# A change to a kernel

A Trainium2 kernel in raw Bass. Each change is traced through the code before it is run; then its result is given, and at the end why.

## The inputs

From the reference program:

~~~python
kernel_name = 'mk_adaln_attn_ffn_d1_seqx_r4_091a1c'
~~~

The reference program's inputs, by name, type and shape:

~~~text
x: float32 [32, 64, 1024]
itok_B_8_3872: int32 [32]
itok_B_0_15: int32 [32]
L0_cond_log_dt: float32 [64]
L0_cond_C: float32 [64, 64, 2]
L0_cond_log_A_real: float32 [64, 64]
L0_cond_A_imag: float32 [64, 64]
L0_cond_D: float32 [64]
L0_attn_Wq: float32 [1024, 1024]
L0_attn_Wk: float32 [256, 1024]
L0_attn_Wv: float32 [256, 1024]
L0_attn_Wo: float32 [1024, 1024]
L0_cond2_weights: float32 [16, 64, 64]
L0_ffn_W_base: float32 [1024, 1024]
L0_ffn_gate_W: float32 [8, 1024]
L0_ffn_A: float32 [8, 8, 1024]
L0_ffn_B: float32 [8, 1024, 8]
~~~

## The kernel

This version passes the check below. Parts that the changes do not touch are left out, as marked.

~~~python
from contextlib import ExitStack
import concourse.bass as bass
import numpy as np
from concourse import mybir
F32 = mybir.dt.float32
F32R = mybir.dt.float32r
I32 = mybir.dt.int32
U32 = mybir.dt.uint32
ALU = mybir.AluOpType
ACT = mybir.ActivationFunctionType
AX_X = mybir.AxisListType.X
P = 128
NB, S, L = 32, 64, 1024
TOK = NB * S
NJ = L // P
NMODE = 64
HD, NKV, REP = 32, 8, 4
NG = NKV // 4
NQT = NG * REP
NPAIR = NB // 2
NE, RANK = 8, 8
NPROJ = NE + NE * RANK
NBASE = NPROJ + L
JOINT = [(0, 256), (256, 676), (676, NBASE)]
NCOND = 16
SCALING = 2.0
HB = 32
HGRP = 8
NHG = S // HGRP
HALF = P // 2
GP = HGRP // 2
KROW = P - 1 + L
ROUND = 12582912.0
SIN_SCALE = 6.283184
TWO_PI = 2.0 * np.pi
def _short(v, bits):
    m, e = np.frexp(v)
    return float(np.ldexp(np.round(m * 2.0 ** bits), int(e) - bits))
PI_A = 6.28125
PI_B = _short(TWO_PI - PI_A, 11)
PI_C = float(TWO_PI - PI_A - PI_B)
CONSTS = {}
def _layout(*fields):
    at = 0
    for name, n in fields:
        CONSTS[name] = (at, n)
        at += n
    return at
NCONST = _layout(("ident", P), ("cos", S), ("sin", S), ("causal", S), ("pos", NJ), ("step", HB),
# ... lines 50 to 52 left out
    def put(name, v):
        at, n = CONSTS[name]
        t[:, at:at + n] = v
# ... lines 56 to 75 left out
def across(ap, n):
    return ap.unsqueeze(1).to_broadcast([ap.shape[0], n, ap.shape[1]])
def along(ap, n):
    return ap.unsqueeze(2).to_broadcast([ap.shape[0], ap.shape[1], n])
def build(nc, x_conv, x_nat, lens, cond, modes, d_skip,
          w_qk, w_v, w_o, w_cond, w_ffn, w_b, consts, out):
    ctx = ExitStack()
    with ctx:
        def sb(name, shape, dt=F32, stack=ctx):
            return stack.enter_context(nc.sbuf_tensor(name, shape, dt))
        def signal(name):
            return ctx.enter_context(nc.semaphore(name))
        def signals(name, ring):
            return [signal(f"{name}{i}") for i in range(ring)]
        kpad = nc.dram_tensor("kpad", [S, KROW + 1], F32, kind="Internal")
        k_dram = nc.dram_tensor("k_rows", [NG, P, TOK], F32, kind="Internal").ap()
        q_dram = nc.dram_tensor("q_rows", [NB, P, NQT, S], F32, kind="Internal").ap()
        v_dram = nc.dram_tensor("v_rows", [TOK, NKV * HD], F32, kind="Internal").ap()
        x1_dram = nc.dram_tensor("x1_scratch", [TOK, L], F32, kind="Internal").ap()
        ps = ctx.enter_context(nc.psum_tensor("ps", [P, 8, 512], F32))
        cst = sb("cst", [P, NCONST])
        def C(name):
            at, n = CONSTS[name]
            return cst[:, at:at + n]
        s12 = ExitStack()
        y = [sb(f"y_{n}", [P, NJ, NB, S], F32R, s12) for n in ("hi", "lo")]
        WR = 3
        W_FIRST = 6
        wraw = sb("wraw", [P, WR, NJ * P], F32, s12)
        wsp = [sb(f"w12_{n}", [P, WR, NJ * P], F32R, s12) for n in ("hi", "lo")]
        s1 = ExitStack()
        TR = 3
        toep = sb("toep", [P, TR, L + HALF], F32, s1)
        XH, XR = 2, 2
# ... lines 110 to 118 left out
        GC = HGRP * HB
# ... lines 120 to 126 left out
        RR = 2
        rot = sb("rot", [P, RR, 512], F32, s2)
        rc = sb("rc", [P, RR, 512], F32, s2)
        SR = 3
# ... lines 131 to 133 left out
        VR = 4
        vc = sb("vc", [P, VR, 2, 2, 4 * HD], F32, s2)
        CR = 3
# ... lines 137 to 143 left out
        used = {}
        def fill(stack, name, upto):
            n = upto - sum(used.get(stack, []))
            take(stack, name, [P, n])
        def take(stack, name, shape, dt=F32):
            used.setdefault(stack, []).append(int(np.prod(shape[1:])))
            return sb(name, shape, dt, stack)
        Y_END = 2 * NJ * NB * S
        W_PART = WR * NJ * P
        ROPE_AT = Y_END + 3 * W_PART
        Q_AT = ROPE_AT + (2 * RR + SR) * 512
        QTOK = TOK // 4
        y_cols = [p[:].rearrange("p j b s -> p j (b s)") for p in y]
        def wo(part, t):
            return y_cols[part][:, 2 * (t % 4):2 * (t % 4) + 2, t // 4 * QTOK:(t // 4 + 1) * QTOK]
        over = ExitStack()
# ... lines 160 to 162 left out
        def wo_raw(t):
            return raw_cols[:, 2 * (t % 4):2 * (t % 4) + 2, t // 4 * QTOK:(t // 4 + 1) * QTOK]
        def ot(part, i):
            return y_cols[part][:, 2 * (i % 2):2 * (i % 2) + 2, 2 * QTOK:3 * QTOK]
        s3 = ExitStack()
        def spare(name, part, j, shape):
            fill(s3, f"before_{name}", (part * NJ + j) * 4 * QTOK + 2 * QTOK)
            return take(s3, name, shape)
        xr = [spare(f"xr_{n}", 0, 4 + n, [P, L]) for n in range(3)]
        craw = spare("craw", 0, 7, [P, NPAIR, S])
        pr = spare("pr", 1, 4, [P, 2, 512])
        x1_first = spare("x1_0", 1, 5, [P, L])
        mix = [spare(f"mix_{n}", 1, 6 + n, [P, NPAIR // 2, P]) for n in range(2)]
        pt = take(s3, "pt", [P, 1024])
        q_1 = take(s3, "q_1", [P, 2, NQT, S])
        q_sb = (q_0, q_1)
        s3.close()
        s4 = ExitStack()
        x1_late = [take(s4, f"x1_{n}", [P, L]) for n in (2, 3)]
        xf_late = take(s4, "xf_1", [P, 2, NJ, P], F32R)
        WB_EARLY = 6
        wb_late = [take(s4, f"wb_{t}", [P, 2, NBASE], F32R) for t in range(WB_EARLY, NJ)]
        fill(s4, "rest_of_y_hi", Y_END // 2)
        NH = NE * RANK
# ... lines 187 to 192 left out
        hw = take(s4, "hw", [P, 2, NH])
        ht = take(s4, "ht", [2 * NH, P], F32R)
        fill(s4, "rest_of_y_lo", Y_END)
        xf = [take(s4, "xf_0", [P, 2, NJ, P], F32R), xf_late]
        WB_FREE = 4
        wb = [take(s4, f"wb_{t}", [P, 2, NBASE], F32R) for t in range(WB_FREE)]
        x1 = [x1_first, take(s4, "x1_1", [P, L])] + x1_late
# ... lines 200 to 211 left out
        ld_cond, ld_cmix = signal("ld_cond"), signal("ld_cmix")
# ... lines 213 to 230 left out
            "pe_conv", "v_mask", "a_yhi", "g_ylo")]
        a_whi, g_wlo, pe_unit = [signal(n) for n in (
            "a_whi", "g_wlo", "pe_unit")]
        pe_v, a_v = signal("pe_v"), signal("a_v")
        pe_m, v_rot, v_rcos, g_rsin, g_rsum = [signal(n) for n in (
            "pe_m", "v_rot", "v_rcos", "g_rsin", "g_rsum")]
        g_zero3, a_w3, v_w3, g_w3 = [signal(n) for n in (
            "g_zero3", "a_w3", "v_w3", "g_w3")]
        pe_s, v_sc, v_max, g_sub, a_exp, v_sum, v_rec, g_prob = [signal(n) for n in (
            "pe_s", "v_sc", "v_max", "g_sub", "a_exp", "v_sum", "v_rec", "g_prob")]
        v_pt, pe_o, a_othi, v_otlo, pe_y, a_pr, g_x1 = [signal(n) for n in (
            "v_pt", "pe_o", "a_othi", "v_otlo", "pe_y", "a_pr", "g_x1")]
        a_p4, g_p4, a_w4, v_w4 = [signal(n) for n in (
            "a_p4", "g_p4", "a_w4", "v_w4")]
        pe_mix, a_xfhi, v_xflo = [signal(n) for n in (
            "pe_mix", "a_xfhi", "v_xflo")]
        pe_f, v_gate, a_gate, v_h, pe_ht, a_hthi, v_htlo, pe_out, v_out = [signal(n) for n in (
            "pe_f", "v_gate", "a_gate", "v_h", "pe_ht", "a_hthi", "v_htlo", "pe_out", "v_out")]
        a_mix, v_causal = signal("a_mix"), signal("v_causal")
        v_wts, v_base = signal("v_wts"), signal("v_base")
        def bank(n):
            return ps[:, n, :]
        PASSES = ((0, 0), (0, 1), (1, 0))
        names64 = ("dt", "ar", "rho", "rho32", "th", "k", "r", "vr", "v32", "e1", "tanh", "sh", "ch",
                   "cm1", "nr", "ni", "den", "t0", "t1", "t2", "gr", "gi", "cr", "ci")
        def M(name):
            return t64[:, names64.index(name), :]
        LOGDT, LOGA, AIM, CRE, CIM = (prm[:, i, :] for i in range(5))
        def load_parameters(sp):
            for half in (slice(0, NMODE), slice(NMODE, P)):
                sp.dma_start(prm[half, :, :], modes).then_inc(ld_prm, 16)
            sp.dma_start(cst[:], consts).then_inc(ld_cst, 16)
            load_x_conv(sp, 0)
            sp.wait_ge(g_zero, 2)
            sp.dma_start(kpad.ap()[:, 0:P - 1], zeros).then_inc(st_zero, 16)
            skip = d_skip.rearrange("(a g u k) -> k a g u", a=1, u=2, k=GP)
            for k in range(GP):
                sp.dma_start(d_at[k * HB:k * HB + 1, :, :], skip[k], allow_slow_non_contiguous=True).then_inc(ld_d, 16)
            sp.dma_start(len_i[:], lens.partition_broadcast(P)).then_inc(ld_len, 16)
        def decay_rates(act):
            act.wait_ge(ld_prm, 16 * 2)
            act.activation(M("dt"), LOGDT, ACT.Exp).then_inc(a_set, 1)
            act.activation(M("ar"), LOGA, ACT.Exp).then_inc(a_set, 1)
            act.wait_ge(v_rho, 1)
            act.activation(M("e1"), M("rho"), ACT.Exp).then_inc(a_set, 1)
            act.activation(M("tanh"), M("rho"), ACT.Tanh, scale=0.5).then_inc(a_set, 1)
        def magnitudes(act, g):
            for i in range(2):
                act.wait_ge(g_mag, 2 * g + i + 1)
                act.activation(mg[:, i, :], mg[:, i, :], ACT.Exp).then_inc(a_mag, 1)
        def sines(act, g):
            act.wait_ge(v_round, 3 * (g + 1))
            for i in range(3):
                act.activation(rn[:, i, :], rn[:, i, :], ACT.Sin, scale=-SIN_SCALE,
                                          bias=C("off_rad")[:, i:i + 1]).then_inc(a_sin, 1)
        def first_magnitudes_and_sines(act):
            magnitudes(act, 0)
            act.wait_ge(v_ang, 1)
            act.wait_ge(ld_cst, 16)
            act.activation(M("sh"), M("r"), ACT.Sin, scale=0.5).then_inc(a_set, 1)
            act.activation(M("ch"), M("r"), ACT.Sin, scale=0.4999998, bias=C("half_pi")).then_inc(a_set, 1)
            sines(act, 0)
        def exponents(gp, g):
            if 2 * g > 0:
                gp.wait_ge(v_tab, 2 * g)
            hs = slice(g * HGRP, (g + 1) * HGRP)
            for i, r in enumerate(("rho32", "rho")):
                gp.tensor_tensor(mg[:, i, :].rearrange("p (h s) -> p h s", s=HB), along(M(r)[:, hs], HB),
                                            across(C("step"), HGRP), ALU.mult).then_inc(g_mag, 1)
        def first_exponents(gp):
            gp.memset(zeros, 0.0).then_inc(g_zero, 1)
            gp.memset(d_at[:], 0.0).then_inc(g_zero, 1)
            gp.wait_ge(ld_cst, 16)
            gp.wait_ge(v_rho, 1)
            exponents(gp, 0)
        def chain(v, ins):
            ins.then_inc(v_set, 1)
            chain.n += 1
            if chain.n > 0:
                v.wait_ge(v_set, chain.n)
        chain.n = 0
        def phase_rates(v):
# ... lines 313 to 324 left out
            chain(v, v.tensor_scalar(M("t1"), M("t0"), ROUND, None, ALU.subtract))
            v.scalar_tensor_tensor(M("v32"), M("vr"), float(HB), M("t1"), ALU.mult, ALU.subtract).then_inc(v_ang, 1)
            v.wait_ge(v_ang, 1)
        def phases(v, g):
            hs = slice(g * HGRP, (g + 1) * HGRP)
            for i, r in enumerate(("v32", "vr")):
                v.tensor_tensor(ph[:, i, :].rearrange("p (h s) -> p h s", s=HB), along(M(r)[:, hs], HB),
                                          across(C("step"), HGRP), ALU.mult).then_inc(v_ph, 1)
            v.wait_ge(v_ph, 5 * g + 2)
            for i, part in enumerate((0, 0, 1)):
                v.tensor_scalar(rn[:, i, :], ph[:, part, :], C("off")[:, i:i + 1], ROUND, ALU.add, ALU.add).then_inc(v_ph, 1)
            v.wait_ge(v_ph, 5 * g + 5)
            for i, part in enumerate((0, 0, 1)):
                v.scalar_tensor_tensor(rn[:, i, :], rn[:, i, :], ROUND, ph[:, part, :],
                                                    ALU.subtract, ALU.subtract).then_inc(v_round, 1)
        def first_tables(v):
            v.wait_ge(ld_cst, 16)
# ... lines 342 to 367 left out
        def tables(v, g):
            hs = slice(g * HGRP, (g + 1) * HGRP)
            v.wait_ge(a_sin, 3 * (g + 1))
            for i, c in enumerate(("cr", "ci")):
                w = rn[:, i, :].rearrange("p (h s) -> p h s", s=HB)
                chain(v, v.tensor_tensor(w, w, along(M(c)[:, hs], HB), ALU.mult))
            chain(v, v.tensor_tensor(rn[:, 0, :], rn[:, 0, :], rn[:, 1, :], ALU.subtract))
            v.wait_ge(a_mag, 2 * (g + 1))
            if g > 0:
                v.wait_ge(pe_k, g)
            v.tensor_tensor(ltab, rn[:, 0, :], mg[:, 0, :], ALU.mult).then_inc(v_tab, 1)
            v.tensor_tensor(rtab, rn[:, 2, :], mg[:, 1, :], ALU.mult).then_inc(v_tab, 1)
        def kernels_pe(pe, g):
            pe.wait_ge(v_tab, 2 * (g + 1))
            if g > 0:
                pe.wait_ge(v_ke, g)
            for u in range(2):
                cols = slice(u * P, (u + 1) * P)
                for r in range(2):
                    rows = slice(r * HALF, (r + 1) * HALF)
                    mm = pe.matmul(ps[:, 6 + r, cols], ltab[rows, cols], rtab[rows, cols], start=True, stop=True)
            mm.then_inc(pe_k, 1)
        def kernels_out(v, g):
            v.wait_ge(pe_k, g + 1)
# ... lines 392 to 396 left out
            high = ps[:, 7, 0:GC].rearrange("p (u b) -> p u b", u=2)
            v.tensor_copy(k, low).then_inc(v_kl, 1)
            v.wait_ge(v_kl, g + 1)
            v.tensor_tensor(k, k, high, ALU.add).then_inc(v_ke, 1)
# ... lines 401 to 403 left out
        def store_kernels(sp, g):
            sp.wait_ge(v_k, g + 1)
            heads = kpad.ap()[g * HGRP:(g + 1) * HGRP, P - 1:P - 1 + L].rearrange("(u k) (a b) -> k a u b", u=2, b=HB)
            for k in range(GP):
                sp.dma_start(heads[k], ksb[k * HB:(k + 1) * HB, g % 2, :, k * HB:(k + 1) * HB]).then_inc(st_k[g % 2 * GP + k], 16)
        def head(n, r):
            return n // GP * HGRP + r * GP + n % GP
        def load_x_conv(sp, t):
            if t >= XR:
                sp.wait_ge(pe_conv, (t - XR + 1) * XH)
            halves = x_conv.rearrange("(c q) h n -> q c h n", c=2)
            for r in range(2):
                first = head(t * XH, r)
                sp.dma_start(xc[r * HALF:(r + 1) * HALF, t % XR, :, :, :], halves[:, :, first:first + XH, :]).then_inc(ld_xc[t % XR], 16)
        def load_toeplitz(sp, n):
            if n - TR + 1 > 0:
                sp.wait_ge(pe_conv, n - TR + 1)
            for r in range(2):
                sp.dma_start(toep[r * HALF:(r + 1) * HALF, n % TR, :],
                             bass.AP(kpad, head(n, r) * (KROW + 1) + 0, [[1, HALF], [1, L + HALF]])).then_inc(ld_toep[n % TR], 16)
        def conv_loads(sp):
            for t in range(1, XR):
# ... lines 426 to 428 left out
            for n in range(S // 2):
# ... lines 430 to 437 left out
                for part in range(2):
                    if n == W_FIRST + 4 * part:
                        sp.dma_start(wraw[:, part, :], w_v[:, part * NJ * P:(part + 1) * NJ * P]).then_inc(ld_w[0], 16)
                if n == W_FIRST + 8:
                    sp.dma_start(wraw[:, 2, :], w_qk[0]).then_inc(ld_w[2], 16)
        def wide(pe, n, c, d, start, stop=False, first=None, end=NJ):
            at = d * P + (1 - c) * HALF
            first = d if first is None else first
            for r in range(2):
                rows = slice(r * HALF, (r + 1) * HALF)
                mm = pe.matmul(ps[:, 2 * (n % 3) + r, first * NB:end * NB], toep[rows, n % TR, at:at + P],
                               xc[rows, n // XH % XR, 1 - c, n % XH, (first - d) * NB:(end - d) * NB],
                               start=start, stop=stop)
            return mm
        def narrow(pe, n, c, d, start, stop=False):
            for half in range(2):
                at = d * P + (1 + half - c) * HALF
                for r in range(2):
                    rows = slice(r * HALF, (r + 1) * HALF)
                    mm = pe.matmul(ps[half * HALF:(half + 1) * HALF, 2 * (n % 3) + r, d * NB:NJ * NB], toep[rows, n % TR, at:at + HALF],
                                   xc[rows, n // XH % XR, 1 - c, n % XH, 0:(NJ - d) * NB],
                                   start=start, stop=stop)
            return mm
        def convolve(pe, n):
# ... lines 462 to 473 left out
            else:
# ... lines 475 to 480 left out
                for d in range(1, NJ // 2):
                    for c in range(2):
                        mm = wide(pe, n, c, d, start=False, stop=(d == NJ // 2 - 1 and c == 1))
            mm.then_inc(pe_conv, 1)
        def conv_matmuls(pe):
            kernels_pe(pe, 0)
            for n in range(S // 2):
                convolve(pe, n)
                if n == 0:
                    kernels_pe(pe, 1)
                if n % GP == 3 and n // GP + 2 < NHG:
                    kernels_pe(pe, n // GP + 2)
        def conv_masks(v):
# ... lines 494 to 503 left out
            for n in range(S // 2):
# ... lines 505 to 519 left out
                if k == 2 and g + 2 < NHG:
                    tables(v, g + 2)
        def y_pair(part, n, i):
            return y[part][:, :, :, head(n, i)]
        def ym_pair(n, i):
            return ym[:, n % 2, i, :].rearrange("p (j b) -> p j b", b=NB)
# ... lines 526 to 555 left out
        NU = NG + NQT
        def w_slot(m):
            return slice(0, 2) if m < 0 else slice((m + 2) % WR, (m + 2) % WR + 1)
        def w_loaded(eng, m):
            s = w_slot(m).start
            eng.wait_ge(ld_w[s], 16 * (2 if m < 0 else (m - 1) // WR + 3 if s == 0 else m // WR + 1))
        def w_users(m):
            return 0 if m <= 0 else 1 if m < WR else m - WR + 2
        def load_weights(sp, m):
            if w_users(m) > 0:
                sp.wait_ge(a_whi, w_users(m))
            if w_users(m) > 0:
                sp.wait_ge(g_wlo, w_users(m))
            s = w_slot(m).start
            sp.dma_start(wraw[:, s, :], w_qk[m]).then_inc(ld_w[s], 16)
        def weight_hi(act, m):
            w_loaded(act, m)
            if w_users(m) > 0:
                act.wait_ge(pe_unit, w_users(m))
            act.activation(wsp[0][:, w_slot(m), :], wraw[:, w_slot(m), :], ACT.Copy).then_inc(a_whi, 1)
        def value_weight_lo(gp, part):
            gp.wait_ge(a_whi, 1)
            return gp.tensor_tensor(wsp[1][:, part, :], wraw[:, part, :], wsp[0][:, part, :].bitcast(F32), ALU.subtract)
        def weight_lo(gp, m):
            gp.wait_ge(a_whi, m + 2)
            gp.tensor_tensor(wsp[1][:, w_slot(m), :], wraw[:, w_slot(m), :],
                                        wsp[0][:, w_slot(m), :].bitcast(F32), ALU.subtract).then_inc(g_wlo, 1)
        NVB = TOK // P // 2
        Z = NU - 1
        TAIL = 4 * (NU - 3)
        ORDER = [(m, g) for m in range(NU - 3) for g in range(4)] + [(m, g) for g in range(4) for m in range(NU - 3, NU)]
        N_Z = [ORDER.index((Z, g)) for g in range(4)]
        LEAD = N_Z[1]
        def next_weights(n):
            return {TAIL - 2: NU - 2, TAIL: NU - 1}.get(n, n // 4 + 1 if n % 4 == 0 and n < TAIL else None)
        def kq_bank(n):
            m, g = ORDER[n]
            return bank(4 * (m % 2) + g) if n < TAIL else bank(4 + (n - TAIL) % 4)
        def tile_done(eng, n):
            m, g = ORDER[n]
            if g < 3:
                eng.wait_ge(pe_m, sum(other < 3 for _, other in ORDER[:n + 1]))
            else:
                eng.wait_ge(pe_unit, m + 2)
        def stores_up_to(n):
            return 16 * sum(2 if k < NVB else 1 for k in range(n % SR, n + 1, SR))
        def stored(eng, n):
            eng.wait_ge(st_stg[n % SR], stores_up_to(n))
# ... lines 604 to 649 left out
        def qkv_matmuls(pe):
# ... lines 651 to 666 left out
            for n, (m, g) in enumerate(ORDER):
# ... lines 668 to 684 left out
                for j in range(NJ):
                    for a, b in PASSES:
                        mm = pe.matmul(kq_bank(n), w[a][:, j, :], yt[b][:, j, g * 512:(g + 1) * 512],
                                       start=(j == 0 and a + b == 0), stop=(j == NJ - 1 and a == 1))
                mm.then_inc(pe_m, 1) if g < 3 else mm.then_inc(pe_unit, 1)
        def v_ready(eng, n):
            if n < NVB - 1:
                eng.wait_ge(pe_v, n + 1)
            else:
                eng.wait_ge(pe_unit, 1)
        def staging_free(eng, n):
            if n >= SR:
                stored(eng, n - SR)
        def qkv_hi(act):
            act.wait_ge(g_ylo, S // 2)
            for n in range(NVB):
                v_ready(act, n)
                staging_free(act, n)
                act.activation(rf[:, n % SR, :], bank(n), ACT.Copy).then_inc(a_v, 1)
            for n in range(4 * NU):
                if next_weights(n) is not None:
# ... lines 706 to 713 left out
        def qkv_rope(v):
            swap = [(i + HD // 2) % HD for i in range(HD)]
            v.wait_ge(g_ylo, S // 2)
            v.tensor_copy(causal[:], across(C("causal"), REP)).then_inc(v_causal, 1)
            for n in range(4 * NU):
                m, g = ORDER[n]
                lead = n - LEAD
                if lead == 0:
                    v.wait_ge(v_causal, 1)
                if 0 <= lead < CR:
                    scale_and_max(v, lead)
# ... lines 725 to 765 left out
        NUNIT = 2 * NPAIR
        FIRST = 2
        STEPS = range(FIRST, NUNIT + 2)
        INV_SQRT = 1.0 / float(np.sqrt(HD))
        W4_TILES = {22: (0,), 24: (1,), 26: (2,), 28: (3,), NUNIT: (4,), NUNIT + 1: (5,)}
        WO_GP = (3, 5, 7)
        WO_LO_V = {2: (0,), 3: (1, 2), 5: (4,), 6: (6,)}
        WO_LO_G = {3: (3,), 4: (5,), 6: (7,)}
        def wo_split(eng, t):
            eng.wait_ge(a_w3, t + 1)
            if sum(n not in WO_GP for n in range(t + 1)) > 0:
                eng.wait_ge(v_w3, sum(n not in WO_GP for n in range(t + 1)))
            if sum(n in WO_GP for n in range(t + 1)) > 0:
                eng.wait_ge(g_w3, sum(n in WO_GP for n in range(t + 1)))
        def wo_hi(act, t):
            act.wait_ge(ld_w3[t], 16)
            act.activation(wo(0, t), wo_raw(t), ACT.Copy).then_inc(a_w3, 1)
        def wo_lo(eng, t):
            eng.wait_ge(a_w3, t + 1)
            ins = eng.tensor_tensor(wo(1, t), wo_raw(t), wo(0, t).bitcast(F32), ALU.subtract)
            ins.then_inc(g_w3 if t in WO_GP else v_w3, 1)
        def load_kv(sp, i):
            if i >= 2:
                sp.wait_ge(pe_s, 2 * (i - 2) + 2)
            if i >= VR:
                sp.wait_ge(pe_o, 2 * (i - VR) + 2)
            sp.dma_start(kc[:, i % 2, :, :], k_dram[:, :, i * P:(i + 1) * P].rearrange("t p k -> p t k")).then_inc(ld_k[i % 2], 16)
            rows = v_dram[i * P:(i + 1) * P, :].rearrange("(b j k) c -> k (b j) c", b=2, j=2)
            for quad in range(4):
                G = quad // 2
                sp.dma_start(vc[quad * HB:(quad + 1) * HB, i % VR, :, :, :].rearrange("p b j c -> p (b j) c"),
                             rows[:, :, G * 4 * HD:(G + 1) * 4 * HD]).then_inc(ld_v[i % VR], 16)
        def load_q(sp, i):
            if i >= 2:
                sp.wait_ge(pe_s, 2 * (i - 2) + 2)
            sp.dma_start(q_sb[i % 2][:], q_dram[2 * i:2 * i + 2].rearrange("b p t s -> p b t s")).then_inc(ld_q[i % 2], 16)
        def load_w3(sp, t):
            sp.dma_start(wo_raw(t), w_o[:, t, :].rearrange("p (n c) -> p n c", n=2)).then_inc(ld_w3[t], 16)
        def store_x1(sp, i):
            sp.wait_ge(g_x1, 2 * i + 2)
            sp.dma_start(x1_dram[i * P:(i + 1) * P, :], xr[i % 3][:]).then_inc(st_x1[i % 3], 16)
        def load_residual(sp, i):
            if i >= 3:
                sp.wait_ge(st_x1[(i - 3) % 3], 16 * ((i - 3) // 3 + 1))
            sp.dma_start(xr[i % 3][:], x_nat[i * P:(i + 1) * P, :]).then_inc(ld_x[i % 3], 16)
# ... lines 811 to 828 left out
        def scores(pe, u):
# ... lines 830 to 839 left out
            for rep in range(REP):
                for G in range(NG):
                    for g in range(4):
                        rows = slice(g * HD, (g + 1) * HD)
                        mm = pe.matmul(ps[G * S:(G + 1) * S, g, rep * S:(rep + 1) * S], q_sb[i % 2][rows, b, G * REP + rep, :],
                                       kc[rows, i % 2, G, b * S:(b + 1) * S], start=True, stop=True)
            mm.then_inc(pe_s, 1)
        def values(pe, u):
            i, b = u // 2, u % 2
            pe.wait_ge(ld_v[i % VR], 16 * 4 * (i // VR + 1))
            pe.wait_ge(v_pt, u + 1)
            pe.wait_ge(v_sc, min(u + CR, NUNIT))
            if u > 0:
                pe.wait_ge(a_othi, u)
                pe.wait_ge(v_otlo, u)
            probs = pt[:].rearrange("p (g r j q) -> p g r j q", g=4, r=REP, j=2)
            for j in range(2):
                for quad in range(4):
# ... lines 858 to 861 left out
                    for g in range(4):
                        mm = pe.matmul(ps[g * HD:(g + 1) * HD, quad, 256:384], vc[rows, i % VR, b, j, g * HD:(g + 1) * HD],
                                       probs[rows, g, :, j, :], start=(j == 0), stop=(j == late))
            mm.then_inc(pe_o, 1)
        def o_banks(G):
            return ps[:, 2 * G:2 * G + 2, 256:384].rearrange("p h (r q) -> p h r q", q=HB)
        def o_heads(part, u, G):
            b = u % 2
            return ot(part, u // 2)[:, G, :].rearrange("p (r h q) -> p h r q", r=REP, h=4)[:, 2 * b:2 * b + 2, :, :]
        def o_hi(act, u):
            act.wait_ge(pe_o, u + 1)
            if u >= 4:
                act.wait_ge(pe_y, 2 * (u // 2 - 1))
            act.activation(o_heads(0, u, 0), o_banks(0), ACT.Copy)
            act.activation(o_heads(0, u, 1), o_banks(1), ACT.Copy).then_inc(a_othi, 1)
        def o_lo(v, u):
            v.wait_ge(a_othi, u + 1)
            v.tensor_tensor(o_heads(1, u, 0), o_banks(0), o_heads(0, u, 0).bitcast(F32), ALU.subtract)
            v.tensor_tensor(o_heads(1, u, 1), o_banks(1), o_heads(0, u, 1).bitcast(F32), ALU.subtract).then_inc(v_otlo, 1)
        STOPS = (0, 8, 18, 24)
        def project(pe, i, n, piece):
# ... lines 883 to 897 left out
            if piece == 2:
                mm.then_inc(pe_y, 1)
        def attention_matmuls(pe):
            scores(pe, CR + 1)
# ... lines 902 to 912 left out
        def sc_groups(u):
            return sc[:, u % CR, :].rearrange("p (g k) -> p g k", k=S)
        def scale_and_max(v, u):
            v.wait_ge(pe_s, u + 1)
            v.scalar_tensor_tensor(sc[:, u % CR, :].rearrange("p (g k) -> p g k", g=4), ps[:, 0:4, 0:256], INV_SQRT,
                                   across(causal[:].rearrange("p r k -> p (r k)"), 4), ALU.mult, ALU.add).then_inc(v_sc, 1)
            v.wait_ge(v_sc, u + 1)
            v.tensor_reduce(stat[:, u % CR, 0, :], sc_groups(u), AX_X, ALU.max).then_inc(v_max, 1)
        def subtract_max(gp, u):
            gp.wait_ge(v_max, u + 1)
            gp.tensor_tensor(sc_groups(u), sc_groups(u), along(stat[:, u % CR, 0, :], S), ALU.subtract).then_inc(g_sub, 1)
        def exponentials(act, u):
            act.wait_ge(g_sub, u + 1)
            act.activation(sc[:, u % CR, :], sc[:, u % CR, :], ACT.Exp).then_inc(a_exp, 1)
        def sums(v, u):
            v.wait_ge(a_exp, u + 1)
            v.tensor_reduce(stat[:, u % CR, 1, :], sc_groups(u), AX_X, ALU.add).then_inc(v_sum, 1)
            v.wait_ge(v_sum, u + 1)
            v.reciprocal(stat[:, u % CR, 2, :], stat[:, u % CR, 1, :]).then_inc(v_rec, 1)
        def normalise(gp, u):
            gp.wait_ge(v_rec, u + 1)
            gp.tensor_tensor(sc_groups(u), sc_groups(u), along(stat[:, u % CR, 2, :], S), ALU.mult).then_inc(g_prob, 1)
        def turn_probs(v, u):
            v.wait_ge(g_prob, u + 1)
            if u > 0:
                v.wait_ge(pe_o, u)
            v.transpose(pt[:], sc[:, u % CR, :]).then_inc(v_pt, 1)
# ... lines 940 to 959 left out
        def add_residual(gp, i, n):
            gp.wait_ge(a_pr, 2 * i + n + 1)
            gp.wait_ge(ld_x[i % 3], 16 * (i // 3 + 1))
            x = xr[i % 3][:, n * 512:(n + 1) * 512]
            gp.tensor_tensor(x, pr[:, n, :], x, ALU.add).then_inc(g_x1, 1)
        def attention_scale(gp):
            for w in range(FIRST, NUNIT + 3):
                u = w + 2
                if u < NUNIT:
                    subtract_max(gp, u)
                if w >= 3:
                    add_residual(gp, (w - 1) // 2 - 1, (w - 1) % 2)
                if u < NUNIT:
                    normalise(gp, u)
                if u == 6:
                    for half in range(2):
                        gp.memset(mix[half][:], 0.0).then_inc(g_zero3, 1)
                if 8 <= u < 8 + NPAIR:
                    gp.wait_ge(v_cidx, 2)
                    i = u - 8
                    gp.indirect_dma_start(craw[:, i, :], None, w_cond.rearrange("n c d -> (n c) d"),
                                          bass.IndirectOffsetOnAxis(ap=cidx[:, i:i + 1], axis=0))\
                      .then_inc(ld_cmix, 16)
        def take_projection(act, i, n):
            act.wait_ge(pe_y, 2 * i + n + 1)
            if i > 0:
                act.wait_ge(g_x1, 2 * (i - 1) + n + 1)
            act.activation(pr[:, n, :], bank(6 + n), ACT.Copy).then_inc(a_pr, 1)
        def attention_hi(act):
            o_hi(act, 0)
            o_hi(act, 1)
            exponentials(act, CR)
            for w in STEPS:
                if w > FIRST:
                    take_projection(act, (w - 1) // 2 - 1, (w - 1) % 2)
                if w < NUNIT:
                    o_hi(act, w)
                if w + 2 < NUNIT:
                    exponentials(act, w + 2)
                for t in W4_TILES.get(w, ()):
                    w4_hi(act, t)
                if w == 8 + NPAIR:
                    act.wait_ge(ld_cmix, 16 * NPAIR)
                    act.wait_ge(g_zero3, 2)
                    for b in range(2):
                        r = slice(b * S, (b + 1) * S)
                        for half in range(2):
                            act.activation(mix[half][r, :, b * S:(b + 1) * S], craw[r, half * 8:half * 8 + 8, :],
                                           ACT.Copy).then_inc(a_mix, 1)
                if w == NUNIT:
                    xf_hi(act, 0)
            take_projection(act, NPAIR - 1, 1)
        def load_x1(sp, i):
            if i >= 4:
                sp.wait_ge(st_out[(i - 4) % 4], 16 * ((i - 4) // 4 + 1))
            if i >= NPAIR - 3:
                sp.wait_ge(st_x1[i % 3], 16 * (i // 3 + 1))
            sp.dma_start(x1[i % 4][:], x1_dram[i * P:(i + 1) * P, :]).then_inc(ld_x1[i % 4], 16)
        def load_w4(sp, t):
            sp.dma_start(wb_raw[t][:, 1, :], w_ffn[:, t, :]).then_inc(ld_w4[t], 16)
        def ffn_transfers(sp):
            sp.wait_ge(pe_y, 2 * NPAIR)
            load_w4(sp, WB_EARLY)
            for half in range(2):
                sp.dma_start(bexp_raw[half * NH:(half + 1) * NH, :], w_b).then_inc(ld_p4, 16)
            for t in range(WB_EARLY + 1, NJ):
                load_w4(sp, t)
            for i in range(NPAIR + 1):
                if i + 2 < NPAIR:
                    load_x1(sp, i + 2)
                if 1 <= i < NPAIR:
                    if 3 * i > 0:
                        sp.wait_ge(v_out, 3 * i)
                    sp.dma_start(out[(i - 1) * P:i * P, :], x1[(i - 1) % 4][:]).then_inc(st_out[(i - 1) % 4], 16)
            for piece, (lo, hi) in enumerate(JOINT):
                sp.wait_ge(v_out, 3 * (NPAIR - 1) + piece + 1)
                cols = slice(max(lo - NPROJ, 0), hi - NPROJ)
                sp.dma_start(out[(NPAIR - 1) * P:, cols], x1[(NPAIR - 1) % 4][:, cols]).then_inc(st_last, 16)
            for i in range(NPAIR - 4, NPAIR - 1):
                sp.wait_ge(st_out[i % 4], 16 * (i // 4 + 1))
            sp.wait_ge(st_last, 16 * 3)
        def mix_channels(pe, i):
            pe.wait_ge(ld_x1[i % 4], 16 * (i // 4 + 1))
            pe.wait_ge(a_mix, 4)
            if i == 0:
                pe.wait_ge(v_sc, NUNIT)
                pe.wait_ge(a_othi, NUNIT)
                pe.wait_ge(v_otlo, NUNIT)
            for half in range(2):
                if 2 * (i - 1) + half + 1 > 0:
                    pe.wait_ge(v_xflo, 2 * (i - 1) + half + 1)
                if half == 1:
                    if i - 1 > 0:
                        pe.wait_ge(a_hthi, i - 1)
                    if i - 1 > 0:
                        pe.wait_ge(v_htlo, i - 1)
                for t in range(4):
                    at = (half * 4 + t) * P
                    mm = pe.matmul(ps[:, half, t * P:(t + 1) * P], x1[i % 4][:, at:at + P], mix[i // 8][:, i % 8, :],
                                   start=True, stop=True)
                mm.then_inc(pe_mix, 1)
        def joint_bank(i, piece):
            return ps[:, 2 + 3 * (i % 2) + piece, :]
        def own_experts(i):
            lo, hi = JOINT[0]
            return joint_bank(i, 0)[:, hi:hi + hi - NPROJ]
        def joint(pe, i, half):
            pe.wait_ge(a_xfhi, 2 * i + half + 1)
            pe.wait_ge(v_xflo, 2 * i + half + 1)
            if half == 0:
                if 3 * (i - 1) > 0:
                    pe.wait_ge(v_out, 3 * (i - 1))
                if i == 1:
                    pe.wait_ge(a_pr, 2 * NPAIR)
            tiles = range(half * 4, half * 4 + 4)
            if i == NPAIR - 1 and half == 1:
                order = [(t, (0,)) for t in tiles] + [(t, (1, 2)) for t in tiles]
            else:
                order = [(t, (0, 1, 2)) for t in tiles]
            for t, pieces in order:
                pe.wait_ge(a_w4, t + 1)
                pe.wait_ge(v_w4, t + 1)
                for a, c in PASSES:
                    for piece in pieces:
                        lo, hi = JOINT[piece]
                        mm = pe.matmul(joint_bank(i, piece)[:, 0:hi - lo], xf[i % 2][:, a, t, :], wb[t][:, c, lo:hi],
                                       start=(t == 0 and a + c == 0), stop=(piece == 0 and t == NJ - 1 and a == 1))
                if t == NJ - 1 and pieces[0] == 0:
                    mm.then_inc(pe_f, 1)
        turned_h = ps[0:2 * NH, 1, 0:P]
        def turn_h(pe, i):
            pe.wait_ge(v_h, i + 1)
            pe.wait_ge(v_xflo, min(2 * (i + 2), 2 * NPAIR))
            if i > 0:
                pe.wait_ge(v_htlo, i)
            pe.transpose(turned_h, hw[:].rearrange("p a n -> p (a n)"), C("ident")).then_inc(pe_ht, 1)
        def experts(pe, i):
            pe.wait_ge(a_hthi, i + 1)
            pe.wait_ge(v_htlo, i + 1)
            for piece, (lo, hi) in enumerate(JOINT):
                col = slice(max(lo - NPROJ, 0), hi - NPROJ)
                dst = joint_bank(i, piece)[:, 0:hi - lo] if piece else own_experts(i)
                pe.matmul(dst, ht[:], bexp_hi[:, col], start=(piece == 0), stop=False)
                mm = pe.matmul(dst, ht[:], bexp_lo[:, col], start=False, stop=True)
                mm.then_inc(pe_out, 1)
        def ffn_matmuls(pe):
            for i in range(NPAIR + 1):
# ... lines 1107 to 1112 left out
                if i >= 1:
                    pe.wait_ge(a_p4, 1)
                    pe.wait_ge(g_p4, 1)
                    experts(pe, i - 1)
                if i < NPAIR:
                    joint(pe, i, 1)
        def xf_hi(act, i):
            if i - 1 > 0:
                act.wait_ge(pe_f, i - 1)
            for half in range(2):
                act.wait_ge(pe_mix, 2 * i + half + 1)
                act.activation(xf[i % 2][:, 0, half * 4:half * 4 + 4, :],
                                           bank(half).rearrange("p (t q) -> p t q", q=P), ACT.Copy).then_inc(a_xfhi, 1)
        def w4_hi(act, t):
            act.wait_ge(ld_w4[t], 16)
            act.activation(wb[t][:, 0, :], wb_raw[t][:, 1, :], ACT.Copy).then_inc(a_w4, 1)
        def w4_lo(v, t):
            v.wait_ge(a_w4, t + 1)
            v.tensor_tensor(wb[t][:, 1, :], wb_raw[t][:, 1, :], wb[t][:, 0, :].bitcast(F32),
                            ALU.subtract).then_inc(v_w4, 1)
        def ffn_hi(act):
            act.wait_ge(pe_y, 2 * NPAIR)
            for t in range(WB_EARLY, NJ):
                w4_hi(act, t)
            act.wait_ge(ld_p4, 16 * 2)
            act.activation(bexp_hi[:], bexp_raw[:], ACT.Copy).then_inc(a_p4, 1)
            for i in range(NPAIR + 1):
                if i >= 1:
                    act.wait_ge(v_gate, GATE_STEPS * (i - 1) + 2)
                    act.activation(gt[:, 0, :], joint_bank(i - 1, 0)[:, 0:NE], ACT.Exp, bias=gs[:, 1:2],
                                               accum_out=gs[:, 2:3]).then_inc(a_gate, 1)
                    if i > 0:
                        act.wait_ge(pe_ht, i)
                    if 3 * (i - 1) > 0:
                        act.wait_ge(pe_out, 3 * (i - 1))
                    act.activation(ht[:], turned_h, ACT.Copy).then_inc(a_hthi, 1)
                if i + 1 < NPAIR:
                    xf_hi(act, i + 1)
        def ffn_expert_lo(gp):
            gp.wait_ge(a_p4, 1)
            gp.tensor_tensor(bexp_lo[:], bexp_raw[:], bexp_hi[:].bitcast(F32), ALU.subtract).then_inc(g_p4, 1)
        GATE_STEPS = 11
        def gate(v, i):
            n0 = GATE_STEPS * i
            def link(k, ins):
                ins.then_inc(v_gate, 1)
                v.wait_ge(v_gate, n0 + k)
            logits = joint_bank(i, 0)[:, 0:NE]
            v.wait_ge(pe_f, i + 1)
            x = x1[i % 4][:, 0:JOINT[0][1] - NPROJ]
            v.tensor_tensor(x, joint_bank(i, 0)[:, NPROJ:JOINT[0][1]], x, ALU.add).then_inc(v_base, 1)
            link(1, v.tensor_reduce(gs[:, 0:1], logits, AX_X, ALU.max))
            link(2, v.tensor_scalar(gs[:, 1:2], gs[:, 0:1], -1.0, None, ALU.mult))
            v.wait_ge(a_gate, i + 1)
            link(3, v.reciprocal(gs[:, 3:4], gs[:, 2:3]))
            link(4, v.tensor_scalar(gt[:, 1, :], gt[:, 0, :], gs[:, 3:4], None, ALU.mult))
            link(5, v.max(gt[:, 2, :], gt[:, 1, :]))
            link(6, v.max_index(gi[:], gt[:, 2, :], gt[:, 1, :]))
            link(7, v.tensor_copy(gt[:, 3, :], gi[:]))
            link(8, v.tensor_tensor(gs[:, 4:5], gt[:, 2, 0:1], gt[:, 2, 1:2], ALU.add))
            v.reciprocal(gs[:, 5:6], gs[:, 4:5]).then_inc(v_gate, 1)
            for k in range(2):
                ins = v.tensor_scalar(gt[:, 4 + k, :], C("iota8"), gt[:, 3, k:k + 1], gt[:, 2, k:k + 1],
                                      ALU.is_equal, ALU.mult)
            ins.then_inc(v_gate, 1)
            v.wait_ge(v_gate, n0 + 10)
            link(11, v.tensor_tensor(gt[:, 6, :], gt[:, 4, :], gt[:, 5, :], ALU.add))
            v.tensor_scalar(gt[:, 7, :], gt[:, 6, :], gs[:, 5:6], SCALING, ALU.mult, ALU.mult).then_inc(v_wts, 1)
            v.wait_ge(v_wts, i + 1)
            if i > 0:
                v.wait_ge(pe_ht, i)
            for copy in range(2):
                ins = v.tensor_tensor(hw[:, copy, :].rearrange("p (e r) -> p e r", r=RANK),
                                      joint_bank(i, 0)[:, NE:NPROJ].rearrange("p (e r) -> p e r", r=RANK),
                                      along(gt[:, 7, :], RANK), ALU.mult)
            ins.then_inc(v_h, 1)
        def xf_lo(v, i):
            for half in range(2):
                v.wait_ge(a_xfhi, 2 * i + half + 1)
                dst, hi = (xf[i % 2][:, part, half * 4:half * 4 + 4, :] for part in (1, 0))
                v.tensor_tensor(dst, bank(half).rearrange("p (t q) -> p t q", q=P), hi.bitcast(F32),
                                            ALU.subtract).then_inc(v_xflo, 1)
        def ffn_gates(v):
            for t in range(WB_EARLY, NJ):
                w4_lo(v, t)
            for i in range(NPAIR + 1):
                if i >= 1:
                    gate(v, i - 1)
                    v.wait_ge(a_hthi, i)
                    v.tensor_tensor(ht[NH:, :], turned_h[NH:, :], ht[NH:, :].bitcast(F32), ALU.subtract).then_inc(v_htlo, 1)
                if i + 1 < NPAIR:
                    xf_lo(v, i + 1)
                if i >= 1:
                    v.wait_ge(v_base, i)
                    for piece, (lo, hi) in enumerate(JOINT):
                        v.wait_ge(pe_out, 3 * (i - 1) + piece + 1)
                        x = x1[(i - 1) % 4][:, max(lo - NPROJ, 0):hi - NPROJ]
                        total = joint_bank(i - 1, piece)[:, 0:hi - lo] if piece else own_experts(i - 1)
                        v.tensor_tensor(x, total, x, ALU.add).then_inc(v_out, 1)
        block = ctx.enter_context(nc.Block())
        @block.sync
        def _(sp):
            load_parameters(sp)
            conv_loads(sp)
            qkv_transfers(sp)
            attention_transfers(sp)
            ffn_transfers(sp)
        @block.gpsimd
        def _(gp):
            first_exponents(gp)
            conv_lo(gp)
            qkv_rope_sin(gp)
            attention_scale(gp)
            ffn_expert_lo(gp)
        @block.scalar
        def _(act):
            decay_rates(act)
            first_magnitudes_and_sines(act)
            conv_hi(act)
            qkv_hi(act)
            attention_hi(act)
            ffn_hi(act)
        @block.vector
        def _(v):
            phase_rates(v)
            first_tables(v)
            conv_masks(v)
            qkv_rope(v)
            attention_softmax(v)
            ffn_gates(v)
        @block.tensor
        def _(pe):
            conv_matmuls(pe)
            qkv_matmuls(pe)
            attention_matmuls(pe)
            ffn_matmuls(pe)
def _layouts(i):
    def head_rows(w, heads):
        return w.reshape(-1, HD, L)[heads].reshape(-1, L)
    def feature_major(w):
        return w.reshape(-1, NJ, P).transpose(2, 1, 0)
# ... lines 1254 to 1273 left out
def kernel(**inputs):
# ... lines 1275 to 1278 left out
    for n, a in enumerate(_layouts({k: np.asarray(v) for k, v in inputs.items()})):
        a = np.ascontiguousarray(a)
        arrays[f"in_{n}_dram"] = a
        args.append(nc.dram_tensor(f"in_{n}_dram", a.shape, mybir.dt.from_np(a.dtype), kind="ExternalInput").ap())
    out = nc.dram_tensor("out_dram", (TOK, L), F32, kind="ExternalOutput").ap()
# ... lines 1284 to 1287 left out
~~~

## The check

Each version is built for the chip and then run in the instruction-level simulator with its race detector on. The run must end, and the outputs must be finite and agree with the reference within bounds. A version can fail by a data race, a semaphore race, a deadlock, NaN or inf, wrong values, a read of memory that it has not written, or a refusal by the build. The simulator fills memory that was never written with NaN and refuses most reads of bytes that still belong to an earlier tile.

## Change 1, to the kernel above

~~~diff
--- before.py
+++ after.py
@@ -172,7 +172,6 @@
         craw = spare("craw", 0, 7, [P, NPAIR, S])
         pr = spare("pr", 1, 4, [P, 2, 512])
         x1_first = spare("x1_0", 1, 5, [P, L])
-        mix = [spare(f"mix_{n}", 1, 6 + n, [P, NPAIR // 2, P]) for n in range(2)]
         pt = take(s3, "pt", [P, 1024])
         q_1 = take(s3, "q_1", [P, 2, NQT, S])
         q_sb = (q_0, q_1)
@@ -234,8 +233,8 @@
         pe_v, a_v = signal("pe_v"), signal("a_v")
         pe_m, v_rot, v_rcos, g_rsin, g_rsum = [signal(n) for n in (
             "pe_m", "v_rot", "v_rcos", "g_rsin", "g_rsum")]
-        g_zero3, a_w3, v_w3, g_w3 = [signal(n) for n in (
-            "g_zero3", "a_w3", "v_w3", "g_w3")]
+        a_w3, v_w3, g_w3 = [signal(n) for n in (
+            "a_w3", "v_w3", "g_w3")]
         pe_s, v_sc, v_max, g_sub, a_exp, v_sum, v_rec, g_prob = [signal(n) for n in (
             "pe_s", "v_sc", "v_max", "g_sub", "a_exp", "v_sum", "v_rec", "g_prob")]
         v_pt, pe_o, a_othi, v_otlo, pe_y, a_pr, g_x1 = [signal(n) for n in (
@@ -246,7 +245,7 @@
             "pe_mix", "a_xfhi", "v_xflo")]
         pe_f, v_gate, a_gate, v_h, pe_ht, a_hthi, v_htlo, pe_out, v_out = [signal(n) for n in (
             "pe_f", "v_gate", "a_gate", "v_h", "pe_ht", "a_hthi", "v_htlo", "pe_out", "v_out")]
-        a_mix, v_causal = signal("a_mix"), signal("v_causal")
+        v_causal = signal("v_causal")
         v_wts, v_base = signal("v_wts"), signal("v_base")
         def bank(n):
             return ps[:, n, :]
@@ -971,9 +970,6 @@
                     add_residual(gp, (w - 1) // 2 - 1, (w - 1) % 2)
                 if u < NUNIT:
                     normalise(gp, u)
-                if u == 6:
-                    for half in range(2):
-                        gp.memset(mix[half][:], 0.0).then_inc(g_zero3, 1)
                 if 8 <= u < 8 + NPAIR:
                     gp.wait_ge(v_cidx, 2)
                     i = u - 8
@@ -998,14 +994,6 @@
                     exponentials(act, w + 2)
                 for t in W4_TILES.get(w, ()):
                     w4_hi(act, t)
-                if w == 8 + NPAIR:
-                    act.wait_ge(ld_cmix, 16 * NPAIR)
-                    act.wait_ge(g_zero3, 2)
-                    for b in range(2):
-                        r = slice(b * S, (b + 1) * S)
-                        for half in range(2):
-                            act.activation(mix[half][r, :, b * S:(b + 1) * S], craw[r, half * 8:half * 8 + 8, :],
-                                           ACT.Copy).then_inc(a_mix, 1)
                 if w == NUNIT:
                     xf_hi(act, 0)
             take_projection(act, NPAIR - 1, 1)
@@ -1040,33 +1028,29 @@
             sp.wait_ge(st_last, 16 * 3)
         def mix_channels(pe, i):
             pe.wait_ge(ld_x1[i % 4], 16 * (i // 4 + 1))
-            pe.wait_ge(a_mix, 4)
             if i == 0:
+                pe.wait_ge(ld_cmix, 16 * NPAIR)
                 pe.wait_ge(v_sc, NUNIT)
                 pe.wait_ge(a_othi, NUNIT)
                 pe.wait_ge(v_otlo, NUNIT)
-            for half in range(2):
-                if 2 * (i - 1) + half + 1 > 0:
-                    pe.wait_ge(v_xflo, 2 * (i - 1) + half + 1)
-                if half == 1:
-                    if i - 1 > 0:
-                        pe.wait_ge(a_hthi, i - 1)
-                    if i - 1 > 0:
-                        pe.wait_ge(v_htlo, i - 1)
-                for t in range(4):
-                    at = (half * 4 + t) * P
-                    mm = pe.matmul(ps[:, half, t * P:(t + 1) * P], x1[i % 4][:, at:at + P], mix[i // 8][:, i % 8, :],
-                                   start=True, stop=True)
-                mm.then_inc(pe_mix, 1)
+            else:
+                pe.wait_ge(v_xflo, 2 * i)
+            for t in range(NJ):
+                for half in range(2):
+                    for b in range(2):
+                        rows, at = slice(b * S, (b + 1) * S), t * P + half * HALF
+                        mm = pe.matmul(ps[half * HALF:(half + 1) * HALF, b, t * S:(t + 1) * S],
+                                       x1[i % 4][rows, at:at + HALF], craw[rows, i, :], start=True, stop=True)
+            mm.then_inc(pe_mix, 1)
         def joint_bank(i, piece):
             return ps[:, 2 + 3 * (i % 2) + piece, :]
         def own_experts(i):
             lo, hi = JOINT[0]
             return joint_bank(i, 0)[:, hi:hi + hi - NPROJ]
         def joint(pe, i, half):
-            pe.wait_ge(a_xfhi, 2 * i + half + 1)
-            pe.wait_ge(v_xflo, 2 * i + half + 1)
             if half == 0:
+                pe.wait_ge(a_xfhi, 2 * i + 2)
+                pe.wait_ge(v_xflo, 2 * i + 2)
                 if 3 * (i - 1) > 0:
                     pe.wait_ge(v_out, 3 * (i - 1))
                 if i == 1:
@@ -1086,13 +1070,16 @@
                                        start=(t == 0 and a + c == 0), stop=(piece == 0 and t == NJ - 1 and a == 1))
                 if t == NJ - 1 and pieces[0] == 0:
                     mm.then_inc(pe_f, 1)
-        turned_h = ps[0:2 * NH, 1, 0:P]
+        def turned_h(i):
+            lo, hi = JOINT[1]
+            return ps[:, 3 + 3 * (i % 2):5 + 3 * (i % 2), hi - lo:hi - lo + HALF]
         def turn_h(pe, i):
             pe.wait_ge(v_h, i + 1)
-            pe.wait_ge(v_xflo, min(2 * (i + 2), 2 * NPAIR))
-            if i > 0:
-                pe.wait_ge(v_htlo, i)
-            pe.transpose(turned_h, hw[:].rearrange("p a n -> p (a n)"), C("ident")).then_inc(pe_ht, 1)
+            for r in range(2):
+                rows = slice(r * HALF, (r + 1) * HALF)
+                mm = pe.matmul(turned_h(i)[:, r, :], hw[rows, :, :].rearrange("p a n -> p (a n)"), C("ident")[rows, rows],
+                               start=False, stop=True)
+            mm.then_inc(pe_ht, 1)
         def experts(pe, i):
             pe.wait_ge(a_hthi, i + 1)
             pe.wait_ge(v_htlo, i + 1)
@@ -1116,13 +1103,16 @@
                     experts(pe, i - 1)
                 if i < NPAIR:
                     joint(pe, i, 1)
+        def xf_batch(i, part, b):
+            return xf[i % 2][:, part, :, b * S:(b + 1) * S]
+        def mixed(b):
+            return bank(b).rearrange("p (t d) -> p t d", d=S)
         def xf_hi(act, i):
             if i - 1 > 0:
                 act.wait_ge(pe_f, i - 1)
-            for half in range(2):
-                act.wait_ge(pe_mix, 2 * i + half + 1)
-                act.activation(xf[i % 2][:, 0, half * 4:half * 4 + 4, :],
-                                           bank(half).rearrange("p (t q) -> p t q", q=P), ACT.Copy).then_inc(a_xfhi, 1)
+            act.wait_ge(pe_mix, i + 1)
+            for b in range(2):
+                act.activation(xf_batch(i, 0, b), mixed(b), ACT.Copy).then_inc(a_xfhi, 1)
         def w4_hi(act, t):
             act.wait_ge(ld_w4[t], 16)
             act.activation(wb[t][:, 0, :], wb_raw[t][:, 1, :], ACT.Copy).then_inc(a_w4, 1)
@@ -1145,7 +1135,7 @@
                         act.wait_ge(pe_ht, i)
                     if 3 * (i - 1) > 0:
                         act.wait_ge(pe_out, 3 * (i - 1))
-                    act.activation(ht[:], turned_h, ACT.Copy).then_inc(a_hthi, 1)
+                    act.activation(ht[:].rearrange("p (r q) -> p r q", r=2), turned_h(i - 1), ACT.Copy).then_inc(a_hthi, 1)
                 if i + 1 < NPAIR:
                     xf_hi(act, i + 1)
         def ffn_expert_lo(gp):
@@ -1187,11 +1177,10 @@
                                       along(gt[:, 7, :], RANK), ALU.mult)
             ins.then_inc(v_h, 1)
         def xf_lo(v, i):
-            for half in range(2):
-                v.wait_ge(a_xfhi, 2 * i + half + 1)
-                dst, hi = (xf[i % 2][:, part, half * 4:half * 4 + 4, :] for part in (1, 0))
-                v.tensor_tensor(dst, bank(half).rearrange("p (t q) -> p t q", q=P), hi.bitcast(F32),
-                                            ALU.subtract).then_inc(v_xflo, 1)
+            for b in range(2):
+                v.wait_ge(a_xfhi, 2 * i + b + 1)
+                v.tensor_tensor(xf_batch(i, 1, b), mixed(b), xf_batch(i, 0, b).bitcast(F32),
+                                ALU.subtract).then_inc(v_xflo, 1)
         def ffn_gates(v):
             for t in range(WB_EARLY, NJ):
                 w4_lo(v, t)
@@ -1199,7 +1188,8 @@
                 if i >= 1:
                     gate(v, i - 1)
                     v.wait_ge(a_hthi, i)
-                    v.tensor_tensor(ht[NH:, :], turned_h[NH:, :], ht[NH:, :].bitcast(F32), ALU.subtract).then_inc(v_htlo, 1)
+                    low = ht[NH:, :].rearrange("p (r q) -> p r q", r=2)
+                    v.tensor_tensor(low, turned_h(i - 1)[NH:, :, :], low.bitcast(F32), ALU.subtract).then_inc(v_htlo, 1)
                 if i + 1 < NPAIR:
                     xf_lo(v, i + 1)
                 if i >= 1:
~~~

### Trace

1. Hunks in order.
 - Allocation: both `mix` tiles leave stack `s3`. `pt` and `q_1` follow in the list.
 - Semaphores: `g_zero3` and `a_mix` are dropped.
 - `attention_scale`: the two memsets of `mix` go.
 - `attention_hi`: the four copies `craw` to `mix` go.
 - `mix_channels`: 64-row matmuls straight from `craw`, into banks 0 and 1, with one `pe_mix` per pair.
 - `joint`: waits `2 * i + 2` once, at half 0.
 - `turned_h`/`turn_h`: moves from bank 1 to spare columns of the two joint banks 3,4 or 6,7, with two matmuls and `start=False`.
 - `xf_hi`, `xf_lo`: split by batch instead of by tile half.
 - `ffn_hi`, `ffn_gates`: `ht` is viewed as two 64-column runs.

2. Removed names. `g_zero3` was incremented in `attention_scale` and awaited in `attention_hi`; both lines go. `a_mix` was incremented in `attention_hi` and awaited in `mix_channels`; both go. The printed code holds no other use. PE now waits `ld_cmix >= 16 * NPAIR` = 256, and 16 gathers add 16 each, so only the full count satisfies it. The data has then landed.

3. Lifetime of `craw`. It starts at (0*8+7)*4*512 + 1024 = 15360 elements and takes 16*64 = 1024, ending at 16384. In `s4`, the y_hi part holds 2048 (`x1_late`) + 2048 (`xf_1`) + 2*2192 (`wb_6`, `wb_7`) = 8480, then a filler to 16384. Nothing of `s4` lands on `craw`, so reading it as late as i = 15 is sound.

4. `mix_channels` shapes. K is 64 rows, M is 64, N is 64. Output columns t*64 reach 7*64+64 = 512, exactly one bank. b = 0 uses rows 0-63 and bank 0; b = 1 uses rows 64-127 and bank 1. Do different row tiles meet in one bank? The bank index is `b`, the same as the row tile, so no. Halves within a bank are column tiles on separate partitions. Each output is a single `start=True` matmul, so cleared bits cost nothing. `else: pe.wait_ge(v_xflo, 2 * i)` protects banks 0 and 1 at i = 1 (2) and i = 15 (30), and each `xf_lo` follows its `a_xfhi`.

5. Counts. `pe_mix` reaches i+1 per pair and `xf_hi` waits `i + 1`. The increment sits on the last matmul, and the Trainium skill's TensorE page says matmuls complete in program order. `a_xfhi` and `v_xflo` still rise by 2 per pair. For i = 15 `joint` waits for 32, which is reached. The half-1 call needs no wait after half 0.

6. `turn_h`. `JOINT[1]` is 420 wide, so columns are 420..483, inside 512. Rows 0-63 go to bank 3 and rows 64-127 to bank 4 when i is even; 6 and 7 when odd. Could `start=False` add to old data? `joint` issues `start=(t == 0 and a + c == 0)` for pieces 1 and 2, clearing the bits of those banks on all four quadrants. Its matmuls write only columns 0..419, so bits at 420..483 are clear and the product overwrites. `experts` also stays in 0..419 there. The next use, pair i+2, begins with another clear, after `v_out`. The token order `(r q)` of `ht` agrees with `ident[rows, rows]`.

7. Bank access around the transpose. ACT reads it after `pe_ht`, DVE after `a_hthi`, and `experts` waits on `a_hthi` and `v_htlo` before writing those banks. This closes. The call order in `ffn_matmuls` is left out.

8. Allocation of `s3`. `take` appends to the stack; only `spare` calls `fill` to reach a given offset. Before the change, `mix_1` starts at (8+7)*2048 + 1024 = 31744 and ends at 32768 = `Y_END` (2*8*32*64). `pt` thus sat at 32768, just past both y tensors, and `q_1` at 33792.
 After the change, the last item before `pt` is `x1_0`: it starts at (8+5)*2048 + 1024 = 27648 and ends at 28672. `pt = take(s3, "pt", [P, 1024])` now occupies 28672..29695, and `q_1` 29696..30719. No fill precedes either.

9. What lives at 28672? Relative to y_lo (16384) it is 12288 = 6*2048, so j = 6. `pt` covers columns 0..1023 of j = 6. `wo(1, 3)` is `y_cols[1][:, 6:8, 0:512]` and `wo(1, 7)` is `y_cols[1][:, 6:8, 512:1024]`. The first half of each, 512 elements, lies exactly under `pt`. `q_1` covers j = 6, columns 1024..2047, token groups 2 and 3 of y_lo; `ot` uses only j 0..3 there.

10. Does some semaphore make the sharing of `pt` harmless? The low parts are written once, by GpSimd: `WO_LO_G = {3: (3,), 4: (5,), 6: (7,)}`, waiting only on `a_w3`. `v.transpose(pt[:], ...)` runs for all 32 units and waits on `g_prob` and `pe_o >= u`. The projections need w_o's low part for all 16 pairs. No printed wait in `turn_probs` names `pe_y`, and `wo_lo` on GpSimd waits on neither `v_pt` nor `pe_o`. The waits on `pe_o` cover only PE work issued before `values(u-1)` ended; projection pieces issued later are not covered. The body of `project` is left out, but it was written for `wo` and `pt` in separate bytes. Even a fully ordered schedule would have transposed probabilities replace weight residues.

11. And `q_1`? `load_q(sp, 1)` skips its wait because `i >= 2` is false, and the DMA writes y_lo, j = 6, token groups 2 and 3. The matmuls in `qkv_matmuls` read `yt[b][:, j, g * 512:(g + 1) * 512]` with b = 1, j = 6, for g = 2 and 3 until the tail ends. `LEAD = N_Z[1]` lets `scale_and_max` for units 0 to 2 begin once group 1 of unit Z is reached, so unit 2, pair 1, needs `q_1` while groups 2 and 3 are still to be multiplied. `scale_and_max(2)` comes at n = `LEAD + 2`, before the last group-3 tiles. The load of pair 1 is thus early and lands on operands PE still reads. The placement of `load_q` in `qkv_transfers` is left out, but `scores` of unit 2 cannot precede it.

12. Weighing. The PSUM and semaphore rewrites of the FFN close: the riskiest, `start=False` in `turn_h`, is closed by the clearing matmul of `joint`. The allocation does not close. Removing `mix` silently slid `pt` and `q_1` into live y_lo and w_o bytes. The first meeting is the `q_1` DMA against the tail matmuls on y_lo, followed by `pt` transposes against the w_o low parts. These engines share no semaphore for those bytes, so the race detector should report a data race before output values are compared; wrong values are the runner-up.

Verdict before the run: it fails with a data race (chance of passing: 4 in 100).

### Result

The version failed with a data race.

~~~text
RaceCondition: Single-core race (core 0)
READ(y_lo) without proper synchronization with prior op WRITE(q_1) that updates ld_q1 to 16, but this READ only waited on ld_q1 >= 0. The prior op is SDMA packets on HWDGE queue of SP (qSPDynamicHW) engines 0,1,2,3,4,5,6,7,8,9,10,11,12,13,14,15 (#211 on engine 0).
Prior Instruction I-411 :  SP DMACopy out=[dt.float32@q_1_set:[[1024, 128], [512, 2], [1, 512]]] in=[dt.float32@q_rows_set+131072:[[512, 128], [65536, 2], [1, 512]]] queue=qSPDynamicHW mode=Copy oob_is_err=True cce_op=AluOpType.bypass single_packet=False ant_dge_precooked=True  update:S[ld_q1]+=16
Current Instruction I-6891 :  PE Matmult out=[dt.float32@ps_set+3072:[[4096, 128], [1, 512]]] in=[dt.float32r@y_lo_set+13312:[[16384, 128], [1, 512]], dt.float32r@w12_hi_set+768:[[3072, 128], [1, 128]]] start_tensor_calc=False stop_tensor_calc=False tile_size=(128, 128) tile_position=(0, 0) 
~~~

## Trying a fix

Steps 8 and 11 found it: the `q_1` write for pair 1 (source offset 131072) hits `y_lo` at 13312 = 29696 - 16384, group 2 of j = 6, read with `ld_q1 >= 0`. One filler to `Y_END` restores `q_1` and `pt` without restoring `mix`.

~~~diff
--- before.py
+++ after.py
@@ -173,4 +173,5 @@
         pr = spare("pr", 1, 4, [P, 2, 512])
         x1_first = spare("x1_0", 1, 5, [P, L])
+        fill(s3, "before_pt", Y_END)
         pt = take(s3, "pt", [P, 1024])
         q_1 = take(s3, "q_1", [P, 2, NQT, S])
~~~

The filler takes 32768 - 28672 = 4096 elements, so `pt` returns to 32768 and `q_1` to 33792, with the stack ending where it did before the change. In `s4`, the printed fill to `Y_END` already fixes `xf_0`. The remaining risk is a second fault that this race hid: `start=False` in `turn_h` beside accumulation groups still open, or the left-out call order in `ffn_matmuls`. The printed waits and counts close, so a pass is likely. Chance of passing: 86 in 100.

The patched version stopped with an error in the simulator.

~~~text
RuntimeError: I-10159: start=False matmul into ps outside an open accumulation group in that PSUM bank (none started, already stopped, or the data belongs to another group): missing start=True?
~~~

### A second try, on top of the first

The first fault is gone and a second one, which it hid, now shows. The message names I-10159, a `start=False` matmul into `ps`, but no bank or columns. The change adds such matmuls only in `turn_h`. Its columns 420..483 belong to no group: `joint` opened the group on 0..419. Its `stop=True` may also close that group before `experts` adds pieces 1 and 2 with `start=False`. Which of the two I-10159 is stays open; both come from placing the transpose in open banks. Using `start=True` there would clear the partial sums' bits. The repair tried here uses a finished bank. Piece 0 is stopped by then, and the 184 columns of `own_experts(i)` stay unused until `experts`, which waits for `a_hthi` and `v_htlo`. One 128-row transpose also keeps two row tiles out of one bank.

~~~diff
--- before.py
+++ after.py
@@ -1073,13 +1073,8 @@
                     mm.then_inc(pe_f, 1)
         def turned_h(i):
-            lo, hi = JOINT[1]
-            return ps[:, 3 + 3 * (i % 2):5 + 3 * (i % 2), hi - lo:hi - lo + HALF]
+            return own_experts(i)[:, 0:P].rearrange("p (r q) -> p r q", r=2)
         def turn_h(pe, i):
             pe.wait_ge(v_h, i + 1)
-            for r in range(2):
-                rows = slice(r * HALF, (r + 1) * HALF)
-                mm = pe.matmul(turned_h(i)[:, r, :], hw[rows, :, :].rearrange("p a n -> p (a n)"), C("ident")[rows, rows],
-                               start=False, stop=True)
-            mm.then_inc(pe_ht, 1)
+            pe.transpose(own_experts(i)[:, 0:P], hw[:].rearrange("p a n -> p (a n)"), C("ident")).then_inc(pe_ht, 1)
         def experts(pe, i):
             pe.wait_ge(a_hthi, i + 1)
~~~

The transpose now writes columns 256..383 of bank 2 or 5, leaving the open groups of pieces 1 and 2 alone. `v_h` follows every read of piece 0 by `gate` and, through `a_gate`, ACT's read; `experts` overwrites with `start=True` after both readers of the transpose. `pe_ht` still rises once per pair, and banks 0 and 1 stay free for mixing. The risk left is the unseen call order in `ffn_matmuls` or a further fault in the new mixing path. Chance of passing: 87 in 100.

The patched version passed the check.

The pass shows that the check reported no race and refused no accumulation in this run; the patched version was not run on a chip. The filler was not run to a pass alone, and the pass does not tell which reading of I-10159 held. The patch cures the `q_1` and `pt` overlap and gives up one part of the change: the two 64-row `turn_h` products in spare columns. Mixing straight from `craw` stays.

## Why change 1 failed

Two tensors on the same bytes need an order between a write of one and any access of the other; the race message gives that rule, and the code gives the overlap. In the first kernel the `mix` tiles, which carried stack `s3` to `Y_END`, gave the protection. A chip could be harmed too: nothing orders the load behind those reads, so q values can replace y_lo operands still to be multiplied.

The second fault has its own rule, from the second message: in the simulator a `start=False` matmul, written as in this kernel, needs an accumulation group still open in its bank. Before the change, `turn_h` used `pe.transpose` into bank 1 and joined no group.

The trace in hindsight. The trace's verdict, a data race, was right. Step 8 decided it with the addresses 28672 and 29696, and step 11 named the exact pair that the message reports. Step 11 leaned on the unseen `qkv_transfers`; the message settles that the load and the read are unordered. Step 12's "share no semaphore for those bytes" is unproven for `pt`: `turn_probs` awaits `pe_o`, and the body of `project` is left out. The overlap of `pt` with the low parts of `wo(1, 3)` and `wo(1, 7)` was not run to a report; the patched version lacks it through the same fill.

The second run contradicts step 12's claim that the FFN rewrites close. Step 6 asked only whether clear bits make the product overwrite, and not whether the check accepts `start=False` outside an open group. By the Trainium skill's PSUM page the bits decide on hardware, so that refusal alone does not show wrong sums on a chip, and the second patch may do no more there than satisfy the check.

To carry over. When a tile is removed from a hand-laid overlay stack, recompute the start of every later `take` that no fill separates from it, and list which other tensors use those bytes from its first write to its last read. When a product moves into a PSUM bank in use, check which accumulation group is open there as well as which bits are clear.
